# A change to a kernel

A Trainium2 kernel in raw Bass. Each change is traced through the code before it is run; then its result is given, and at the end why.

## The inputs

From the reference program:

~~~python
kernel_name = 'mk_seq_postln_d1_jaxref_r8_4600a5'
~~~

The reference program's inputs, by name, type and shape:

~~~text
L0_attn_x: float32 [4, 1024, 256]
L0_attn_wq: float32 [256, 2048]
L0_attn_wk: float32 [256, 512]
L0_attn_wv: float32 [256, 64]
L0_attn_wo: float32 [256, 256]
L0_ffn_in_gamma: float32 [256]
L0_ffn_in_beta: float32 [256]
L0_ffn_agg_w: float32 [256, 256]
L0_ffn_agg_b: float32 [256]
L0_ffn_pn_gamma: float32 [256]
L0_ffn_pn_beta: float32 [256]
L0_ffn_d1_w: float32 [256, 1024]
L0_ffn_d1_b: float32 [1024]
L0_ffn_d2_w: float32 [1024, 256]
L0_ffn_d2_b: float32 [256]
L0_ffn_bc_w: float32 [256, 256]
L0_ffn_bc_b: float32 [256]
L0_ffn_gate_w: float32 [256, 256]
L0_ffn_gate_b: float32 [256]
L0_ffn_out_gamma: float32 [256]
L0_ffn_out_beta: float32 [256]
~~~

## The kernel

This version passes the check below. Parts that the changes do not touch are left out, as marked.

~~~python
from contextlib import ExitStack
import concourse.bass as bass
from concourse import mybir
from concourse.alu_op_type import AluOpType as ALU
P = 128
D = 256
KT = D // P
SEQ, BATCH = 1024, 4
CHUNK = 512
NCH = SEQ * BATCH // CHUNK
NSTORE = BATCH
TILES = CHUNK // P
HEADS, GROUPS, REP = 16, 4, 4
DV = D // HEADS
VW = DV + 1
BLK, FRONT = 64, 32
NBLK = CHUNK // BLK
EXT = BLK + FRONT
KSPLIT = EXT + 3 * BLK
XW = EXT + CHUNK
KEYS = FRONT + 2 * BLK
H = 1024
HT = H // P
STEPS = 4
WPART, WV0, WV = (1 + REP) * P, (1 + REP) * P, GROUPS * DV
WALL = GROUPS * WPART + WV
WSTART = [0] + [WV + g * WPART for g in range(1, GROUPS)]
WEND = [WV + (g + 1) * WPART if g else WPART for g in range(GROUPS)]
EPS1, EPS2 = 1e-5, 1e-6
EPILOGUE = {(2, "A"): ["OT0"], (2, "B"): ["OP0"], (2, "C"): ["BN0"], (3, "A"): ["OT1"], (3, "B"): ["OP1"], (3, "C"): ["BN1"],
            (4, "A"): ["NM0"], (4, "B"): ["X1T0", "NM1"], (5, "A"): ["G0"], (5, "B"): ["X1T1"], (6, "A"): ["G1"]}
EPILOGUE_THOUGHT = EPILOGUE | {(3, "B"): ["OP1", "NM0"], (4, "A"): ["X1T0"], (4, "B"): ["G0", "NM1"], (5, "A"): ["X1T1"],
                               (5, "B"): ["G1"], (6, "A"): []}
PREPARE = {(11, "B"): ["XT0"], (12, "A"): ["XT1"], (12, "B"): ["XTE"]}
THOUGHT = [("TX", 0, (5, "B")), ("TM", 0, (5, "C")), ("TN", 0, (6, "A")), ("TA", 0, (6, "B")), ("TM", 1, (6, "C"))]
for n in range(STEPS):
    THOUGHT += [("TT", n, (7 + 2 * n, "A")), ("TH", n, (7 + 2 * n, "B")), ("TD", n, (8 + 2 * n, "A"))]
    THOUGHT += [("TM", n + 2, (8 + 2 * n, "B"))] if n < STEPS - 1 else []
THOUGHT += [("TU", 0, (14, "B")), ("TB0", 0, (15, "A")), ("TB1", 0, (15, "B"))]
PE_FED = ("V0", "V1", "OT0", "OT1", "X1T0", "X1T1", "XT0", "XT1", "XTE")
FINAL = ["FA0", "FA1", "FX0", "FB0", "FB1", "FX1", "FC0", "FC1", "FG0", "FG1", None, "FD0", "FD1", None, None, "FE0", "FE1"]
FINAL_SPREAD = FINAL[:8] + [None] * 7 + ["FG0", "FG1", None, "FD0", "FD1", None, None, "FE0", "FE1"]
FINAL_S, FINAL_E, FINAL_S3 = 0, 7, 12
MISC_JOBS = {"V0", "V1", "OT0", "OT1", "OP0", "OP1", "X1T0", "X1T1", "G0", "G1", "XT0", "XT1", "XTE", "TN", "TA", "TT", "TH", "TD", "TU", "TB0", "TB1"}
N_EPI, N_PREP, N_THOUGHT = 8, 3, sum(name in MISC_JOBS for name, _, _ in THOUGHT)
PROJECT = {(0, "A"): "K", (0, "B"): "E", (1, "A"): 0, (1, "B"): 1, (2, "A"): 2, (3, "A"): 3}
PROJECT_LAST = {(1, "A"): "K", (1, "B"): "E", (2, "A"): 0, (2, "B"): 1, (3, "A"): 2, (3, "B"): 3}
PJOBS = ["K", "E", 0, 1, 2, 3]
def plan(it, kind):
    steps = {(1, "A"): [("V0", it)], (1, "B"): [("V1", it)]}
    if kind == "first":
        steps[4, "C"], steps[5, "C"] = [("WH", 0)], [("WL", 0)]
    def add(at, names, arg):
        steps.setdefault(at, []).extend((n, arg) for n in names)
    if kind != "first":
        for at, names in (EPILOGUE_THOUGHT if kind == "thought" else EPILOGUE).items():
            add(at, names, it - 1)
    if kind == "thought":
        for name, n, at in THOUGHT:
            add(at, [name], n)
    if kind != "last":
        for at, names in PREPARE.items():
            add(at, names, it + 1)
    if kind in ("final", "last"):
        starts = [(FINAL_S, ("S", it - 5, (it - 5) * 2)), (FINAL_E, ("E", it - 1, (it - 5) * 2 + 1))]
        if kind == "last":
            starts.append((FINAL_S3, ("S", 3, 6)))
        for slot, arg in starts:
            for n, name in enumerate(FINAL_SPREAD if slot == FINAL_S else FINAL):
                at = (slot + n // 3, "ABC"[n % 3])
                if name and at[0] < 16:
                    add(at, [name], arg)
    if kind == "last":
        add((15, "B"), ["OT0"], it)
        add((15, "C"), ["OP0", "BN0"], it)
    return steps
def misc_base(it):
    if isinstance(it, int) and it == 0:
        return N_PREP
    return it * (2 + N_EPI + N_PREP) - N_EPI + N_PREP
def build(nc, x_steps, w_all, wo_t, gate_t, agg_t, bc_t, d1_t, d2_t, d1b_t, vec128, vec4, rope, mask_std,
          mask_edge, ident_bf, ident_f, out):
    f32, f32r, bf16 = mybir.dt.float32, mybir.dt.float32r, mybir.dt.bfloat16
    ACT = mybir.ActivationFunctionType
    AX = mybir.AxisListType
    ctx = ExitStack()
    with ctx:
        sb = lambda n, s, d=f32: ctx.enter_context(nc.sbuf_tensor(n, s, d))
        ps = lambda n, s: ctx.enter_context(nc.psum_tensor(n, s, f32))
        sem = lambda n: ctx.enter_context(nc.semaphore(n))
        w_hi, w_lo = sb("w_hi", [P, KT, WALL], f32r), sb("w_lo", [P, KT, WALL], f32r)
        og_hi, og_lo = sb("og_hi", [P, 2, KT, D], f32r), sb("og_lo", [P, 2, KT, D], f32r)
        agg_w, bc_w = sb("agg_w", [P, KT, D]), sb("bc_w", [P, KT, D])
        d1_w, d2_w, d1_b = sb("d1_w", [P, KT, H]), sb("d2_w", [P, HT, D]), sb("d1_b", [P, HT])
        v128, v4 = sb("v128", [P, 4, D]), sb("v4", [BATCH, 6, D])
        gate_b, out_gamma, out_beta, bc_b = (v128[:, n, :] for n in range(4))
        in_gamma, in_beta, agg_b, pn_gamma, pn_beta, d2_b = (v4[:, n, :] for n in range(6))
        rope_sb = sb("rope_sb", [P, 2, XW])
        std_sb, edge_sb = sb("std_sb", [P, 2 * BLK], bf16), sb("edge_sb", [P, 2, KEYS], bf16)
        id_bf, id_f = sb("id_bf", [P, P], bf16), sb("id_f", [P, P])
        x_in = sb("x_in", [P, 1 + TILES, D])
        wv_sb = sb("wv_sb", [P, KT, 2 * WV], f32r)
        v_low = sb("v_low", [P, 3, GROUPS, DV])
        x_hi, x_lo = sb("x_hi", [P, KT, XW], f32r), sb("x_lo", [P, KT, XW], f32r)
        rope_c, rope_s = sb("rope_c", [P, 2, CHUNK]), sb("rope_s", [P, 2, CHUNK])
        q_sb = sb("q_sb", [P, 2, 2, NBLK, P])
        k_ext, k_sb = sb("k_ext", [P, EXT]), sb("k_sb", [P, 2, NBLK, KEYS])
        v_sb, vf_sb = sb("v_sb", [P, NBLK, GROUPS, VW]), sb("vf_sb", [P, GROUPS, 4 * VW])
        neg_max = sb("neg_max", [P, 4, 2])
        prob = sb("prob", [P, 2, 4, KEYS])
        prob_f = sb("prob_f", [P, 2, 4, FRONT])
        prob_t = sb("prob_t", [P, 2, 5 * P])
        rcp, o_sb = sb("rcp", [P, 2, 4]), sb("o_sb", [P, NBLK, P])
        e_hi, e_lo = (sb(n, [P, KT, 2 * P], f32r) for n in ("e_hi", "e_lo"))
        y, x1, z = sb("y", [P, TILES, D]), sb("x1", [P, TILES, D]), sb("z", [P, TILES, D])
        og_w = x1[:, :, :].rearrange("p (a k) d -> p a k d", a=2)
        store = sb("store", [P, 2, NSTORE, TILES * D])
        stats, mv = sb("stats", [P, TILES, 6]), sb("mv", [P, TILES, 2])
        rstd, half_pow = sb("rstd", [P, 3, TILES]), sb("half_pow", [P, TILES])
        minus_one = sb("minus_one", [P, TILES])
        eps1, eps2 = sb("eps1", [P, TILES]), sb("eps2", [P, TILES])
        carry = sb("carry", [1, 1])
        f1 = d1_w[:, 0, :].rearrange("p (t d) -> p t d", t=TILES)
        f2 = d1_w[:, 1, :].rearrange("p (t d) -> p t d", t=TILES)
        f_x, f_o = d2_w[:, 0:TILES, :], d2_w[:, TILES:2 * TILES, :]
        fstats, fmv = sb("fstats", [P, TILES, 6]), sb("fmv", [P, TILES, 2])
        frstd = [sb(f"frstd{n}", [P, 3, TILES]) for n in range(2)]
        bc_sb = sb("bc_sb", [P, BATCH, D])
        last_x, th, tn = (bc_sb[0:BATCH, n, :] for n in range(3))
        tst, tmv, trs = sb("tst", [BATCH, 6]), sb("tmv", [BATCH, 2]), sb("trs", [BATCH, 2])
        t_t, hid, hid_g = sb("t_t", [P, KT, BATCH]), sb("hid", [P, HT, BATCH]), sb("hid_g", [P, HT, BATCH])
        stage_w = store[:, :, :, :].rearrange("p a n d -> p (a n d)")[:, 0:KT * WALL].rearrange("p (k n) -> p k n", k=KT)
        pj = [ps(f"pj{n}", [P, 512]) for n in range(2)]
        s_ps = [ps(f"s_ps{n}", [P, 512]) for n in range(2)]
        pt_ps, pf_ps = ps("pt_ps", [P, 512]), ps("pf_ps", [P, 512])
        pv_ps, misc = ps("pv_ps", [P, 512]), ps("misc", [P, 512])
        misc_bank, first_banks = misc, [misc, s_ps[0], s_ps[1]]
        v_ps = misc[:, 0:3 * 2 * WV].rearrange("p (t s g d) -> p t s g d", t=3, s=2, g=GROUPS)
        w_loaded, id_loaded, c_loaded, ffn_loaded = [sem(f"w_loaded{g}") for g in range(GROUPS)], sem("id_loaded"), sem("c_loaded"), sem("ffn_loaded")
        x_loaded, rope_loaded, edge_loaded, res_loaded = sem("x_loaded"), sem("rope_loaded"), sem("edge_loaded"), sem("res_loaded")
        const_step, const_set, hi_split, w_split = sem("const_step"), sem("const_set"), sem("hi_split"), [sem(f"w_split{g}") for g in range(GROUPS)]
        proj_done, rope_mul, rope_add, k_ready = sem("proj_done"), sem("rope_mul"), sem("rope_add"), sem("k_ready")
        s_done, max_done, exp_done = sem("s_done"), sem("max_done"), sem("exp_done")
        t_done, pt_ready, pv_done, rcp_done, o_ready, front_ready = sem("t_done"), sem("pt_ready"), sem("pv_done"), sem("rcp_done"), sem("o_ready"), sem("front_ready")
        misc_done, misc_read, xhi_ready = sem("misc_done"), sem("misc_read"), sem("xhi_ready")
        bn_done, mv_ready, ve_ready, rstd_ready, x1_ready = sem("bn_done"), sem("mv_ready"), sem("ve_ready"), sem("rstd_ready"), sem("x1_ready")
        tanh_ready, x1_stored, tail_x = sem("tanh_ready"), sem("x1_stored"), sem("tail_x")
        f_gated, f_sum, f_bn, f_mv, f_ve, f_rstd = sem("f_gated"), sem("f_sum"), sem("f_bn"), sem("f_mv"), sem("f_ve"), sem("f_rstd")
        f_norm, f_scaled, f_added, stored = sem("f_norm"), sem("f_scaled"), sem("f_added"), sem("stored")
        f_beta, f_out, v_low_ready = sem("f_beta"), sem("f_out"), sem("v_low_ready")
        og_split, og_ready, ehi_ready = sem("og_split"), sem("og_ready"), sem("ehi_ready")
        th_rows, th_mv, th_ve, th_rstd = sem("th_rows"), sem("th_mv"), sem("th_ve"), sem("th_rstd")
        th_link, gelu_ready = sem("th_link"), sem("gelu_ready")
        S_N, Q_N, P_N = 32, 16, 24
        P_FIRST = len(PJOBS)
        def thought_jobs(kind):
            return N_THOUGHT if kind in ("final", "last", "tail") else 0
        def walk(kind, it, place, state):
            for name, arg in state["steps"].get(place, []):
                idx = state["base"] + state["n"]
                if name in MISC_JOBS:
                    state["n"] += 1
                yield name, arg, idx
        def state_of(it, kind):
            return {"steps": plan(it, kind), "base": misc_base(it) + thought_jobs(kind), "n": 0}
        def columns(what):
            return {"K": (0, KSPLIT), "E": (KSPLIT, XW)}.get(what, (EXT, XW))
        def proj_at(g, j, place):
            table = PROJECT_LAST if g == 3 else PROJECT
            what = table.get((j, place))
            return None if what is None else (6 * g + PJOBS.index(what), what)
        def chunks(eng, body):
            body(0, "first")
            with eng.Fori(1, 4) as it:
                body(it, "store")
            body(4, "thought")
            with eng.Fori(5, 7) as it:
                body(it, "final")
            body(7, "last")
        s3, e7 = ("S", 3, 6), ("E", 7, 7)
        tail_plan = [("FD1", s3), ("OT1", 7), ("NM0", 7), ("FX0", e7), ("FE0", s3), ("OP1", 7), ("BN1", 7), ("X1T0", 7), ("NM1", 7), ("G0", 7), ("FE1", s3),
                     ("FX1", e7), ("X1T1", 7), ("FA0", e7), ("FB0", e7), ("G1", 7), ("FC0", e7), ("FA1", e7), ("FB1", e7)]
        tail_plan += [(n, e7) for n in ("FG0", "FD0", "FC1", "FG1", "FD1", "FE0", "FE1")]
        def tail_bank(name):
            return {"X1T0": s_ps[0], "X1T1": s_ps[1]}.get(name, misc)
        def tail_steps():
            idx = misc_base(7) + N_THOUGHT + 2 + N_EPI + 2
            for name, arg in tail_plan:
                yield name, arg, idx
                if name in MISC_JOBS:
                    idx += 1
        thought_over = misc_base(5) + N_THOUGHT
        def sources(src, n):
            if src == "S":
                at = bass.ds(n, 1)
                xs, ts = (store[:, k, at, :].rearrange("p a (t d) -> p (a t) d", t=TILES) for k in range(2))
                return xs, ts, bc_sb[:, at, :]
            return x1[:, :, :], z[:, :, :], bc_sb[:, bass.ds(n - NSTORE, 1), :]
        block = ctx.enter_context(nc.Block())
        @block.sync
        def _(sp):
            def load_x(n):
                sp.dma_start(x_in[0:EXT, 0, :], x_steps[bass.ds(n, 1), 0:EXT, :].rearrange("a p d -> (a p) d")).then_inc(x_loaded, 16)
                sp.dma_start(x_in[:, 1:, :], x_steps[bass.ds(n, 1), EXT:XW, :].rearrange("a (t p) d -> (a p) t d", p=P)).then_inc(x_loaded, 16)
            def load_rope(n, half):
                sp.dma_start(rope_sb[:], rope[bass.ds(half, 1)].rearrange("a p c n -> (a p) c n")).then_inc(rope_loaded, 16)
            def load_edge(half):
                sp.dma_start(edge_sb[:], mask_edge[bass.ds(half, 1)].rearrange("a p u n -> (a p) u n")).then_inc(edge_loaded, 16)
            def load_w(g):
                cols = slice(WSTART[g], WEND[g] if g else WPART + WV)
                sp.dma_start(stage_w[:, :, cols], w_all[:, :, cols]).then_inc(w_loaded[g], 16)
            sp.dma_start(id_f[:], ident_f).then_inc(id_loaded, 16)
            load_x(0)
            load_w(0)
            load_rope(0, 0)
            sp.dma_start(id_bf[:], ident_bf).then_inc(c_loaded, 16)
            sp.dma_start(std_sb[:], mask_std).then_inc(c_loaded, 16)
            load_edge(0)
            for g in range(1, GROUPS):
                load_w(g)
            for dst, src in ((og_w[:, 0, :, :], wo_t), (og_w[:, 1, :, :], gate_t), (agg_w[:], agg_t), (bc_w[:], bc_t), (d1_w[:], d1_t),
                             (d2_w[:], d2_t), (d1_b[:], d1b_t), (v128[:], vec128), (v4[:], vec4)):
                sp.dma_start(dst, src).then_inc(ffn_loaded, 16)
            def store_x1(n):
                sp.dma_start(store[:, 0, bass.ds(n, 1), :].rearrange("p a d -> p (a d)"), x1[:, :, :].rearrange("p t d -> p (t d)")).then_inc(x1_stored, 16)
            def output(n, fi):
                for a in range(2):
                    sp.wait_ge(f_out, 2 * fi + a + 2)
                    sp.dma_start(out[bass.ds(n, 1), a * 2 * P:(a + 1) * 2 * P].rearrange("a (t p) d -> (a p) t d", p=P),
                                 f_o[:, 2 * a:2 * a + 2, :]).then_inc(stored, 16)
            def body(it, kind):
                if kind != "last":
                    sp.wait_ge(misc_done, misc_base(it) + thought_jobs(kind))
                    load_x(it + 1)
                if kind != "first":
                    sp.wait_ge(x1_ready, it * 2)
                if kind in ("store", "thought"):
                    store_x1(it - 1)
                if kind == "thought":
                    sp.wait_ge(x1_stored, (BATCH - 1) * 16)
                    sp.dma_start(last_x[0:BATCH - 1], store[P - 1:P, 0, 0:BATCH - 1, (TILES - 1) * D:]).then_inc(tail_x, 16)
                    sp.dma_start(last_x[BATCH - 1:], x1[P - 1:P, TILES - 1, :]).then_inc(tail_x, 16)
                sp.dma_start(y[:], x_steps[bass.ds(it, 1), EXT:XW, :].rearrange("a (t p) d -> (a p) t d", p=P)).then_inc(res_loaded, 16)
                if kind in ("final", "last"):
                    output(it - 5, (it - 5) * 2)
                if kind != "last":
                    half = {"first": 0, "thought": 1, "final": 1}.get(kind)
                    nxt = half if half is not None else (it + 1) // NSTORE
                    sp.wait_ge(rope_mul, it * P_N + P_N)
                    load_rope(it + 1, nxt)
                if kind in ("final", "last"):
                    output(it - 1, (it - 5) * 2 + 1)
                if kind != "last":
                    sp.wait_ge(s_done, it * S_N + 3 * 8 + 2)
                    load_edge(nxt)
            chunks(sp, body)
            output(3, 6)
            output(7, 7)
            sp.wait_ge(stored, NCH * 32 + 16)
        @block.tensor
        def _(pe):
            mm = nc.tensor.matmul
            def split_mm(o, w, x):
                for k in range(KT):
                    for n, (a, b) in enumerate(((w_hi, x_hi), (w_hi, x_lo), (w_lo, x_hi))):
                        last = mm(o, w(a, k), x(b, k), start=(k == 0 and n == 0), stop=(k == KT - 1 and n == 2))
                return last
            def project(idx, g, what):
                if not (isinstance(idx, int) and idx < 2):
                    pe.wait_ge(rope_mul, idx - 1)
                bank = pj[PJOBS.index(what) % 2]
                col = WSTART[g] + (0 if what in ("K", "E") else (1 + what) * P)
                lo, hi = columns(what)
                split_mm(bank[:, 0:hi - lo], lambda a, k: a[:, k, col:col + P],
                         lambda b, k: b[:, k, lo:hi]).then_inc(proj_done, 1)
            def scores(it, g, j, pair):
                pe.wait_ge(rope_add, it * P_N + g * P_FIRST + 2 * pair + 4)
                if pair == 0:
                    pe.wait_ge(k_ready, it * GROUPS + g + 1)
                if not (isinstance(it, int) and it == 0 and g == 0 and j == 0):
                    pe.wait_ge(exp_done, it * S_N + g * 8 + 2 * j + pair - 1)
# ... lines 282 to 290 left out
                else:
                    last = mm(bank[:, :, FRONT:], id_bf[:], std_sb[:, None, :].broadcast_to([P, 2, 2 * BLK]), start=False, stop=True)
                last.then_inc(s_done, 1)
            def transposes(quad, par):
                pe.wait_ge(front_ready, quad + 1)
                if not (isinstance(quad, int) and quad == 0):
                    pe.wait_ge(pt_ready, quad)
                for n in range(4):
                    nc.tensor.transpose(pt_ps[:, n * P:(n + 1) * P], prob[:, par, n, FRONT:], id_f[:])
                nc.tensor.transpose(pf_ps[:, 0:P], prob_f[:, par, :, :].rearrange("p n k -> p (n k)"), id_f[:]).then_inc(t_done, 1)
            def values(quad, par, g, j):
                pe.wait_ge(pt_ready, quad + 1)
                if not (isinstance(quad, int) and quad == 0):
                    pe.wait_ge(o_ready, quad)
                mm(pv_ps[:, 0:4 * VW], prob_t[:, par, 4 * P:], vf_sb[:, g, :], start=True, stop=False)
                for n in range(4):
                    last = mm(pv_ps[:, n * VW:(n + 1) * VW], prob_t[:, par, n * P:(n + 1) * P],
                              v_sb[:, 2 * j + n % 2, g, :], start=False, stop=(n == 3))
                last.then_inc(pv_done, 1)
            def to_misc(idx):
                if not (isinstance(idx, int) and idx == 0):
                    pe.wait_ge(misc_read, idx)
            def step(name, arg, idx, misc=misc):
# ... lines 314 to 325 left out
                elif name in ("XT0", "XT1", "XTE"):
# ... lines 327 to 331 left out
                    else:
                        k = int(name[2])
                        for t in range(TILES):
                            last = nc.tensor.transpose(misc[:, t * P:(t + 1) * P], x_in[:, 1 + t, k * P:(k + 1) * P], id_f[:])
                elif name in ("OT0", "OT1"):
                    pe.wait_ge(o_ready, arg * Q_N + Q_N - 2 + 2 * int(name[2]))
                    for u in range(4):
                        last = nc.tensor.transpose(misc[:, u * P:(u + 1) * P], o_sb[:, 4 * int(name[2]) + u, :], id_f[:])
                elif name in ("OP0", "OP1", "G0", "G1"):
                    if name == "OP0":
                        pe.wait_ge(og_ready, 1)
                    w = 0 if name[0] == "O" else 1
                    for t in range(2):
                        last = split_mm(misc[:, t * D:(t + 1) * D], lambda a, k: (e_hi if a is w_hi else e_lo)[:, k, t * P:(t + 1) * P],
                                        lambda b, k: (og_hi if b is x_hi else og_lo)[:, w, k, :])
                elif name in ("X1T0", "X1T1"):
                    a = int(name[3])
                    pe.wait_ge(x1_ready, arg * 2 + a + 1)
# ... lines 350 to 383 left out
            def body(it, kind):
                st = state_of(it, kind)
                x_read = None
                for q in range(Q_N):
                    g, j = q // 4, q % 4
                    quad = it * Q_N + q
                    for pair, place in ((0, "A"), (1, "B")):
                        scores(it, g, j, pair)
                        if pair == 0 and (kind != "first" or q >= 2):
                            if q == 2:
                                pe.wait_ge(misc_read, st["base"] + 2)
                            values(quad - 2, q % 2, (q - 2) % Q_N // 4, (q - 2) % 4)
                        for name, arg, idx in walk(kind, it, (q, place), st):
                            step(name, arg, idx)
                            if name == "XTE":
                                x_read = idx + 1
                        p = proj_at(g, j, place)
                        if p and not (kind == "last" and g == 3):
                            if p[0] == 18:
                                pe.wait_ge(misc_read, x_read)
                            if kind == "first" and p[1] == "K" and g < GROUPS - 1:
                                pe.wait_ge(w_split[g + 1], 1)
                            project(P_FIRST + it * P_N + p[0], (g + 1) % 4, p[1])
                        if pair == 0 and (kind != "first" or q >= 1):
                            transposes(quad - 1, (q - 1) % 2)
                    for name, arg, idx in walk(kind, it, (q, "C"), st):
                        step(name, arg, idx)
                        if name == "XTE":
                            x_read = idx + 1
# ... lines 413 to 419 left out
        def _(dve):
            v = nc.vector
            def rotate(idx, what):
                dve.wait_ge(proj_done, idx + 1)
                if not (isinstance(idx, int) and idx < 2):
                    dve.wait_ge(rope_add, idx - 1)
                par = PJOBS.index(what) % 2
                lo, hi = columns(what)
                n, half = hi - lo, P // 2
                v.tensor_tensor(rope_c[:, par, 0:n], pj[par][:, 0:n], rope_sb[:, 0, lo:hi], ALU.mult)
                v.tensor_tensor(rope_s[half:P, par, 0:n], pj[par][0:half, 0:n], rope_sb[0:half, 1, lo:hi], ALU.mult)
                v.tensor_tensor(rope_s[0:half, par, 0:n], pj[par][half:P, 0:n], rope_sb[half:P, 1, lo:hi], ALU.mult).then_inc(rope_mul, 1)
            def row_max(idx, pair, slot):
                dve.wait_ge(s_done, idx + 1)
                v.tensor_reduce(out=neg_max[:, slot, :], in_=s_ps[pair][:, 0:2 * KEYS].rearrange("p (u n) -> p u n", u=2),
                                axis=AX.X, op=ALU.max, negate=True).then_inc(max_done, 1)
            def normalize(quad, par):
                dve.wait_ge(pv_done, quad + 1)
                units = pv_ps[:, 0:4 * VW].rearrange("p (n e) -> p n e", e=VW)
                v.reciprocal(rcp[:, par, :], units[:, :, DV]).then_inc(rcp_done, 1)
            def normalize_out(quad, par, g, j):
                dve.wait_ge(rcp_done, quad + 1)
                units = pv_ps[:, 0:4 * VW].rearrange("p (r u e) -> p r u e", r=2, e=VW)
                dst = o_sb[:, 2 * j:2 * j + 2, g * 2 * DV:(g + 1) * 2 * DV].rearrange("p u (r d) -> p r u d", r=2)
                v.tensor_tensor(dst, units[:, :, :, 0:DV], rcp[:, par, :].rearrange("p (r u) -> p r u", r=2)[:, :, :, None].broadcast_to([P, 2, 2, DV]),
                                ALU.mult).then_inc(o_ready, 1)
            def statistics(src, a, st, m, link, n, done):
                for t in (2 * a, 2 * a + 1):
                    last = v.bn_stats(st[:, t, :], src[:, t, :])
                last.then_inc(link, 1)
                dve.wait_ge(link, n + 1)
                v.memset(carry[:], 0.0)
                for t in (2 * a, 2 * a + 1):
                    last = v.bn_aggr(m[:, t, :], st[:, t, :])
                last.then_inc(done, 1)
            def th_norm(rows, gamma, n):
                v.bn_stats(tst[:], rows).then_inc(th_link, 1)
                chain()
                v.bn_aggr(tmv[:], tst[:]).then_inc(th_mv, 1)
                dve.wait_ge(th_mv, n + 1)
                v.scalar_tensor_tensor(out=tn, in0=rows, scalar=tmv[:, 0:1], in1=gamma, op0=ALU.subtract, op1=ALU.mult).then_inc(th_link, 1)
            links = [0]
            def chain():
                links[0] += 1
                dve.wait_ge(th_link, links[0])
            def step(name, arg, idx, misc=misc):
                if name in MISC_JOBS:
                    dve.wait_ge(misc_done, idx + 1)
                if name in ("V0", "V1"):
                    a = int(name[1])
                    if a == 0:
                        if not (isinstance(arg, int) and arg == 0):
                            dve.wait_ge(pv_done, arg * Q_N)
                        else:
                            dve.wait_ge(const_set, 1)
                    half = P // 2
                    def values_to(dst, rows, tiles):
                        return v.tensor_tensor(dst, v_ps[rows, tiles, 0], v_low[rows, tiles, :, :], ALU.add)
                    dve.wait_ge(v_low_ready, arg * 2 + a + 1)
                    values_to(v_sb[:, 4 * a + 1:4 * a + 4:2, :, 0:DV], slice(0, P), slice(0, 2))
                    values_to(v_sb[half:P, 4 * a:4 * a + 4:2, :, 0:DV], slice(0, half), slice(0, 2))
                    if a == 0:
                        values_to(v_sb[0:half, 2:5:2, :, 0:DV], slice(half, P), slice(0, 2))
                        values_to(v_sb[0:half, 0, :, 0:DV], slice(0, half), 2)
                        for n in range(4):
                            last = values_to(vf_sb[n * FRONT:(n + 1) * FRONT, :, n * VW:n * VW + DV], slice(BLK, EXT), 2)
                    else:
                        last = values_to(v_sb[0:half, 6, :, 0:DV], slice(half, P), 0)
                    last.then_inc(misc_read, 1)
                elif name in ("XT0", "XT1", "XTE"):
                    dve.wait_ge(xhi_ready, arg * 3 + ("XT0", "XT1", "XTE").index(name) + 1)
                    if name == "XTE":
                        dst, hi, src = x_lo[:, :, 0:EXT], x_hi[:, :, 0:EXT], misc[:, 0:KT * EXT].rearrange("p (k n) -> p k n", k=KT)
                    else:
                        k = int(name[2])
                        dst, hi, src = x_lo[:, k, EXT:], x_hi[:, k, EXT:], misc[:, :]
                    v.tensor_tensor(dst, src, hi.bitcast(f32), ALU.subtract).then_inc(misc_read, 1)
                elif name in ("OT0", "OT1", "X1T0", "X1T1"):
                    a = int(name[-1])
                    dve.wait_ge(ehi_ready, arg * 4 + a + (1 if name[0] == "O" else 3))
                    lo, hi, src = e_lo[:, :, :], e_hi[:, :, :].bitcast(f32), misc[:, :].rearrange("p (k n) -> p k n", k=KT)
                    if name[0] == "O":
                        src = misc[:, :].rearrange("p (u h q) -> p h u q", u=4, h=2)
                        lo, hi = (x.rearrange("p h (u q) -> p h u q", u=4) for x in (lo, hi))
                    v.tensor_tensor(lo, src, hi, ALU.subtract).then_inc(misc_read, 1)
                elif name in ("OP0", "OP1"):
                    a = int(name[2])
                    if a == 0:
                        dve.wait_ge(res_loaded, arg * 16 + 16)
                    v.tensor_tensor(y[:, 2 * a:2 * a + 2, :], misc[:, :].rearrange("p (t d) -> p t d", t=2), y[:, 2 * a:2 * a + 2, :], ALU.add).then_inc(misc_read, 1)
                    last_res[a] = idx + 1
                elif name in ("BN0", "BN1"):
                    a = int(name[2])
                    dve.wait_ge(misc_read, last_res[a])
                    statistics(y, a, stats, mv, bn_done, arg * 2 + a, mv_ready)
                elif name in ("G0", "G1"):
                    a = int(name[1])
                    if a == 0:
                        free_z(arg)
                    v.tensor_tensor(z[:, 2 * a:2 * a + 2, :], misc[:, :].rearrange("p (t d) -> p t d", t=2),
                                    gate_b[:, None, :].broadcast_to([P, 2, D]), ALU.add).then_inc(misc_read, 1)
                elif name[0] == "F":
                    final(name, *arg)
                elif name[0] == "T":
                    thought(name, arg, idx)
            last_res = [0, 0]
            state = {"kind": None}
            def free_z(arg):
                if isinstance(arg, int) and arg == 0:
                    return
                dve.wait_ge(tanh_ready, arg * 2)
                if state["kind"] not in ("store", "thought"):
                    dve.wait_ge(f_gated, (arg - NSTORE) * 4 + 1)
            def final(name, src, n, fi):
                xs, ts, b = sources(src, n)
                if name[1] not in "ABGD":
                    return
                a = int(name[2])
                tiles = slice(2 * a, 2 * a + 2)
                if name[1] == "A":
                    dve.wait_ge(tanh_ready, n * 2 + (a + 1 if src == "E" else 2))
                    dve.wait_ge(misc_read, thought_over)
                    v.scalar_tensor_tensor(out=f1[:, tiles, :], in0=ts[:, tiles, :], scalar=1.0, in1=b.broadcast_to([P, 2, D]), op0=ALU.add, op1=ALU.mult).then_inc(f_gated, 1)
                    if state["kind"] == "tail":
                        dve.wait_ge(f_gated, 2 * fi + a + 2)
                        v.tensor_tensor(f1[:, tiles, :], f1[:, tiles, :], xs[:, tiles, :], ALU.add).then_inc(f_sum, 1)
                elif name[1] == "G":
                    dve.wait_ge(f_norm, 2 * fi + a + 1)
                    v.tensor_tensor(f2[:, tiles, :], f2[:, tiles, :], out_gamma[:, None, :].broadcast_to([P, 2, D]), ALU.mult).then_inc(f_scaled, 1)
                    if state["kind"] == "tail":
                        dve.wait_ge(f_beta, 2 * fi + a + 1)
                        dve.wait_ge(f_scaled, 2 * fi + a + 1)
                        v.tensor_tensor(f2[:, tiles, :], f2[:, tiles, :], f_x[:, tiles, :], ALU.add).then_inc(f_added, 1)
                elif name[1] == "B":
                    dve.wait_ge(f_sum, 2 * fi + a + 1)
                    statistics(f1, a, fstats, fmv, f_bn, 4 * fi + a, f_mv)
                else:
                    dve.wait_ge(f_added, 2 * fi + a + 2)
                    statistics(f2, a, fstats, fmv, f_bn, 4 * fi + 2 + a, f_mv)
            def thought(name, n, idx):
                rows = misc[0:BATCH, 0:D]
                if name == "TX":
                    dve.wait_ge(ffn_loaded, 144)
                    v.tensor_scalar(out=bc_b, in0=bc_b, scalar1=0.5, scalar2=None, op0=ALU.mult).then_inc(th_link, 1)
                    chain()
                    dve.wait_ge(tail_x, 32)
                    th_norm(last_x, in_gamma, 0)
                elif name == "TM":
                    chain()
                    dve.wait_ge(th_rstd, n + 1)
                    v.scalar_tensor_tensor(out=tn, in0=tn, scalar=trs[:, 1:2], in1=in_beta if n == 0 else pn_beta, op0=ALU.mult, op1=ALU.add).then_inc(th_rows, 1)
                elif name in ("TN", "TT", "TU"):
                    v.tensor_copy(t_t[:, :, :], misc[:, 0:KT * BATCH].rearrange("p (k b) -> p k b", k=KT)).then_inc(misc_read, 1)
                elif name == "TA":
                    v.tensor_tensor(th, rows, agg_b, ALU.add).then_inc(misc_read, 1)
                    dve.wait_ge(misc_read, idx + 1)
                    th_norm(th, pn_gamma, 1)
                elif name == "TH":
                    v.tensor_tensor(hid[:], misc[:, 0:HT * BATCH].rearrange("p (m b) -> p m b", m=HT), d1_b[:, :, None].broadcast_to([P, HT, BATCH]), ALU.add).then_inc(misc_read, 1)
                elif name == "TD":
                    v.tensor_tensor(tn, rows, d2_b, ALU.add).then_inc(misc_read, 1)
                    dve.wait_ge(misc_read, idx + 1)
                    last = v.tensor_tensor(th, th, tn, ALU.add)
                    if n < STEPS - 1:
                        last.then_inc(th_link, 1)
                        chain()
                        th_norm(th, pn_gamma, 2 + n)
                    else:
                        last.then_inc(th_rows, 1)
                else:
                    a = int(name[2])
                    v.scalar_tensor_tensor(out=bc_sb[:, 2 * a:2 * a + 2, :], in0=misc[:, :].rearrange("p (b d) -> p b d", b=2), scalar=0.5,
                                           in1=bc_b[:, None, :].broadcast_to([P, 2, D]), op0=ALU.mult, op1=ALU.add).then_inc(misc_read, 1)
            v.memset(vf_sb[:], 0.0).then_inc(const_step, 1)
            dve.wait_ge(const_step, 1)
            for n in range(4):
                v.memset(vf_sb[n * FRONT:(n + 1) * FRONT, :, n * VW + DV:(n + 1) * VW], 1.0)
            v.memset(eps1[:], EPS1)
            v.memset(eps2[:], EPS2)
            v.memset(frstd[0][:], 0.0).then_inc(f_gated, 1)
            v.memset(half_pow[:], -0.5).then_inc(f_added, 1)
            v.memset(minus_one[:], -1.0).then_inc(f_out, 1)
            v.memset(carry[:], 0.0).then_inc(stored, 16)
            v.memset(v_sb[:, :, :, DV:VW], 1.0).then_inc(const_set, 1)
            def low_part(g):
                dve.wait_ge(hi_split, g + 1)
                cols = slice(WSTART[g], WEND[g])
                if g == 0:
                    v.tensor_tensor(wv_sb[:, :, WV:], stage_w[:, :, WV0:WV0 + WV], wv_sb[:, :, 0:WV].bitcast(f32), ALU.subtract)
                v.tensor_tensor(w_lo[:, :, cols], stage_w[:, :, cols], w_hi[:, :, cols].bitcast(f32), ALU.subtract).then_inc(w_split[g], 1)
            for n, name in enumerate(("XT0", "XT1", "XTE")):
                step(name, 0, n, first_banks[n])
            low_part(0)
            dve.wait_ge(rope_loaded, 16)
            for n, what in enumerate(PJOBS):
                rotate(n, what)
                if what == "E":
                    low_part(1)
            def body(it, kind):
                state["kind"] = kind
                st = state_of(it, kind)
                for q in range(Q_N):
                    g, j = q // 4, q % 4
                    quad = it * Q_N + q
                    for pair, place in ((0, "A"), (1, "B")):
                        row_max(it * S_N + q * 2 + pair, pair, (q * 2 + pair) % 4)
                        if pair == 0 and (kind != "first" or q >= 2):
                            normalize(quad - 2, q % 2)
                            if q in (2, 4) and kind != "first":
                                dve.wait_ge(misc_done, st["base"] + 1 + q)
                            normalize_out(quad - 2, q % 2, (q - 2) % Q_N // 4, (q - 2) % 4)
                        for name, arg, idx in walk(kind, it, (q, place), st):
                            step(name, arg, idx)
                        p = proj_at(g, j, place)
                        if p and not (kind == "last" and g == 3):
                            if p[0] == 18:
                                dve.wait_ge(rope_loaded, it * 16 + 32)
                            rotate(P_FIRST + it * P_N + p[0], p[1])
                    for name, arg, idx in walk(kind, it, (q, "C"), st):
                        step(name, arg, idx)
            chunks(dve, body)
            state["kind"] = "tail"
            for n in (2, 1):
                normalize(NCH * Q_N - n, n % 2)
                normalize_out(NCH * Q_N - n, n % 2, 3, 4 - n)
            for name, arg, idx in tail_steps():
                step(name, arg, idx, tail_bank(name))
        @block.scalar
        def _(act):
            sc = nc.scalar
            def exps(quad, q, pair):
                idx = 2 * quad + pair
                act.wait_ge(max_done, idx + 1)
                if not (isinstance(quad, int) and quad < 2):
                    act.wait_ge(t_done, quad - 1)
                for u in range(2):
                    last = sc.activation(prob[:, q % 2, 2 * pair + u, :], s_ps[pair][:, u * KEYS:(u + 1) * KEYS], ACT.Exp,
                                         bias=neg_max[:, (q * 2 + pair) % 4, u:u + 1], scale=1.0)
                last.then_inc(exp_done, 1)
            def gather_front(quad, q):
                act.wait_ge(exp_done, 2 * quad + 2)
                sc.copy(prob_f[:, q % 2, :, :], prob[:, q % 2, :, 0:FRONT]).then_inc(front_ready, 1)
            def copy_transposed(quad, par):
                act.wait_ge(t_done, quad + 1)
                if not (isinstance(quad, int) and quad < 2):
                    act.wait_ge(pv_done, quad - 1)
                sc.copy(prob_t[:, par, 0:4 * P], pt_ps[:, :])
                sc.copy(prob_t[:, par, 4 * P:], pf_ps[:, 0:P]).then_inc(pt_ready, 1)
            def spread_keys(stage, par):
                act.wait_ge(rope_add, stage * P_FIRST + 2)
                sc.copy(k_sb[:, par, 0, FRONT:FRONT + BLK], k_ext[:, 0:BLK])
                sc.copy(k_sb[:, par, 1:, FRONT:FRONT + BLK], k_sb[:, par, 0:NBLK - 1, FRONT + BLK:])
                sc.copy(k_sb[:, par, :, 0:FRONT], k_ext[:, None, BLK:].broadcast_to([P, NBLK, FRONT])).then_inc(k_ready, 1)
            def apply_norm(dst, src, a, work, done):
                for t in (2 * a, 2 * a + 1):
                    last = sc.activation(dst[:, t, :], src[:, t, :], ACT.Identity, bias=work[:, 2, t:t + 1], scale=work[:, 1, t:t + 1])
                last.then_inc(done, 1)
            def free_x1(arg, kind):
                if kind in ("store", "thought"):
                    act.wait_ge(x1_stored, arg * 16)
                else:
                    act.wait_ge(x1_stored, NSTORE * 16)
                    act.wait_ge(f_added, (arg - NSTORE) * 4 + 1)
            def step(name, arg, idx, kind, misc=misc):
# ... lines 684 to 688 left out
                if name in ("XT0", "XT1", "XTE"):
# ... lines 690 to 693 left out
                    else:
                        sc.copy(x_hi[:, int(name[2]), EXT:], misc[:, :]).then_inc(xhi_ready, 1)
                elif name in ("OT0", "OT1"):
                    a = int(name[2])
                    dst = e_hi[:, :, :].rearrange("p h (u q) -> p h u q", u=4)
                    sc.copy(dst, misc[:, :].rearrange("p (u h q) -> p h u q", u=4, h=2)).then_inc(ehi_ready, 1)
                elif name in ("X1T0", "X1T1"):
                    a = int(name[3])
                    sc.copy(e_hi[:, :, :], misc[:, :].rearrange("p (k n) -> p k n", k=KT)).then_inc(ehi_ready, 1)
                elif name == "WH":
                    act.wait_ge(ffn_loaded, 144)
                    sc.copy(og_hi[:], og_w).then_inc(og_split, 1)
                elif name in ("NM0", "NM1"):
                    a = int(name[2])
                    act.wait_ge(rstd_ready, arg * 2 + a + 1)
                    if a == 0 and not (isinstance(arg, int) and arg == 0):
                        free_x1(arg, kind)
                    apply_norm(x1, y, a, rstd, x1_ready)
                elif name in ("G0", "G1"):
                    act.wait_ge(misc_read, idx + 1)
                    a = int(name[1])
                    src = z[:, 2 * a:2 * a + 2, :].rearrange("p t d -> p (t d)")
                    dst = src
                    if kind in ("store", "thought"):
                        dst = store[:, 1, bass.ds(arg, 1), a * 2 * D:(a + 1) * 2 * D].rearrange("p a d -> p (a d)")
                    sc.activation(dst, src, ACT.Tanh, scale=0.5).then_inc(tanh_ready, 1)
                elif name == "TH":
                    act.wait_ge(misc_read, idx + 1)
                    sc.activation(hid_g[:], hid[:], ACT.Gelu).then_inc(gelu_ready, 1)
                elif name in ("FC0", "FC1"):
                    a = int(name[2])
                    act.wait_ge(f_rstd, 4 * arg[2] + a + 1)
                    act.wait_ge(f_out, 2 * arg[2] + 1)
                    apply_norm(f2, f1, a, frstd[0], f_norm)
                elif name in ("FE0", "FE1"):
                    a = int(name[2])
                    fi = arg[2]
# ... lines 731 to 734 left out
            def high_part(g):
                act.wait_ge(w_loaded[g], 16)
                cols = slice(WSTART[g], WEND[g])
                if g == 0:
                    sc.copy(wv_sb[:, :, 0:WV], stage_w[:, :, WV0:WV0 + WV])
                sc.copy(w_hi[:, :, cols], stage_w[:, :, cols]).then_inc(hi_split, 1)
# ... lines 741 to 745 left out
            def body(it, kind):
                st = state_of(it, kind)
                for q in range(Q_N):
                    g, j = q // 4, q % 4
                    quad = it * Q_N + q
                    for pair, place in ((0, "A"), (1, "B")):
                        copies = [s for s in walk(kind, it, (q, place), st)]
                        early = [s for s in copies if pair == 1 and s[0] in PE_FED]
                        for name, arg, idx in early:
                            step(name, arg, idx, kind)
                        exps(quad, q, pair)
                        if pair == 1:
                            gather_front(quad, q)
                        for name, arg, idx in copies:
                            if (name, arg, idx) not in early:
                                step(name, arg, idx, kind)
                        if pair == 0 and not (kind == "first" and q == 0):
                            copy_transposed(quad - 1, (q - 1) % 2)
                        if place == "A" and j > 0:
                            p = proj_at(g, j - 1, "B")
                            if p and p[1] == "E" and not (kind == "last" and g == 3):
                                spread_keys(it * GROUPS + g + 1, (g + 1) % 2)
                    for name, arg, idx in walk(kind, it, (q, "C"), st):
                        step(name, arg, idx, kind)
            chunks(act, body)
            copy_transposed(NCH * Q_N - 1, 1)
            for name, arg, idx in tail_steps():
                step(name, arg, idx, "tail", tail_bank(name))
        @block.gpsimd
        def _(pool):
# ... lines 776 to 795 left out
            def inverse_root(m, a, work, eps, ve, n, done):
                h = slice(2 * a, 2 * a + 2)
                gp.tensor_tensor(work[:, 0, h], m[:, h, 1], eps[:, h], ALU.add).then_inc(ve, 1)
                gp.tensor_tensor(work[:, 2, h], m[:, h, 0], minus_one[:, h], ALU.mult).then_inc(ve, 1)
                pool.wait_ge(ve, 3 * n + 2)
                gp.tensor_tensor(work[:, 1, h], work[:, 0, h], half_pow[:, h], ALU.pow).then_inc(ve, 1)
                pool.wait_ge(ve, 3 * n + 3)
                gp.tensor_tensor(work[:, 2, h], work[:, 2, h], work[:, 1, h], ALU.mult).then_inc(done, 1)
            def th_inverse_root(n):
                pool.wait_ge(th_mv, n + 1)
                gp.tensor_tensor(trs[:, 0:1], tmv[:, 1:2], eps2[0:BATCH, 0:1], ALU.add).then_inc(th_ve, 1)
                pool.wait_ge(th_ve, n + 1)
                gp.tensor_tensor(trs[:, 1:2], trs[:, 0:1], half_pow[0:BATCH, 0:1], ALU.pow).then_inc(th_rstd, 1)
            def step(name, arg, idx):
                if name == "WL":
                    pool.wait_ge(og_split, 1)
                    gp.tensor_tensor(og_lo[:], og_w, og_hi[:].bitcast(f32), ALU.subtract).then_inc(og_ready, 1)
                elif name in ("BN0", "BN1"):
                    a = int(name[2])
                    pool.wait_ge(mv_ready, arg * 2 + a + 1)
# ... lines 816 to 818 left out
                elif name[0] == "F":
                    src, n, fi = arg
                    xs, _, _ = sources(src, n)
                    a = int(name[2])
                    if isinstance(fi, int) and fi == NCH - 1 and name[1] in "AG":
                        return
                    tiles = slice(2 * a, 2 * a + 2)
                    if name[1] == "A":
                        pool.wait_ge(f_gated, 2 * fi + a + 2)
                        if src == "S":
                            pool.wait_ge(x1_stored, n * 16 + 16)
                        gp.tensor_tensor(f1[:, tiles, :], f1[:, tiles, :], xs[:, tiles, :], ALU.add).then_inc(f_sum, 1)
                    elif name[1] == "X":
                        if src == "E":
                            pool.wait_ge(x1_ready, n * 2 + a + 1)
                        gp.tensor_tensor(f_x[:, tiles, :], xs[:, tiles, :], out_beta[:, None, :].broadcast_to([P, 2, D]), ALU.add).then_inc(f_beta, 1)
                    elif name[1] in "BD":
                        first = name[1] == "B"
# ... lines 837 to 850 left out
            def body(it, kind):
                st = state_of(it, kind)
                for q in range(Q_N):
                    g, j = q // 4, q % 4
                    for place in "ABC":
                        for name, arg, idx in walk(kind, it, (q, place), st):
                            step(name, arg, idx)
                        p = proj_at(g, j, place)
                        if p and not (kind == "last" and g == 3):
                            add(it * GROUPS + g + 1, (g + 1) % 2, p[1])
# ... lines 861 to 863 left out
def kernel(**inputs):
# ... lines 865 to 871 left out
    def split_rows(w, tiles):
        return np.ascontiguousarray(w.reshape(tiles, P, -1).transpose(1, 0, 2))
    x = a["L0_attn_x"]
    steps = []
    for it in range(NCH):
# ... lines 877 to 900 left out
    NEG = -1e30
    i, k = np.arange(BLK)[:, None], np.arange(2 * BLK)[None, :]
    std = np.where((k > i) & (k <= i + BLK), 0.0, NEG)
    edge = np.zeros((2, BLK, 2, KEYS))
    edge[:, :, :, FRONT:] = std[:, None, :]
    edge[1, :, 0, :FRONT + BLK] = NEG
    edge[1, :, 1, :FRONT] = np.where(np.arange(FRONT)[None, :] <= i, 0.0, NEG)
    std2, edge2 = np.concatenate([std, std]).astype(bf), np.concatenate([edge, edge], axis=1).astype(bf)
    vec = lambda names, n: np.ascontiguousarray(np.broadcast_to(np.stack([a["L0_ffn_" + x] for x in names]), (n, len(names), D)))
# ... lines 910 to 919 left out
    args = [nc.dram_tensor(n, v.shape, mybir.dt.from_np(v.dtype), kind="ExternalInput").ap() for n, v in arrays.items()]
    out = nc.dram_tensor("out", (NCH, CHUNK, D), mybir.dt.float32, kind="ExternalOutput").ap()
# ... lines 922 to 926 left out
~~~

## The check

Each version is built for the chip and then run in the instruction-level simulator with its race detector on. The run must end, and the outputs must be finite and agree with the reference within bounds. A version can fail by a data race, a semaphore race, a deadlock, NaN or inf, wrong values, a read of memory that it has not written, or a refusal by the build. The simulator fills memory that was never written with NaN and refuses most reads of bytes that still belong to an earlier tile.

## Change 1, to the kernel above

~~~diff
--- before.py
+++ after.py
@@ -39,8 +39,8 @@
 THOUGHT += [("TU", 0, (14, "B")), ("TB0", 0, (15, "A")), ("TB1", 0, (15, "B"))]
 PE_FED = ("V0", "V1", "OT0", "OT1", "X1T0", "X1T1", "XT0", "XT1", "XTE")
 FINAL = ["FA0", "FA1", "FX0", "FB0", "FB1", "FX1", "FC0", "FC1", "FG0", "FG1", None, "FD0", "FD1", None, None, "FE0", "FE1"]
-FINAL_SPREAD = FINAL[:8] + [None] * 7 + ["FG0", "FG1", None, "FD0", "FD1", None, None, "FE0", "FE1"]
-FINAL_S, FINAL_E, FINAL_S3 = 0, 7, 12
+FINAL_SPREAD = FINAL[:6] + [None] * 5 + ["FC0", None, None, "FC1", None, "FG0", "FG1", "FD0", "FD1", None, None, "FE0", "FE1"]
+FINAL_S, FINAL_E, FINAL_S3 = 0, 7, 13
 MISC_JOBS = {"V0", "V1", "OT0", "OT1", "OP0", "OP1", "X1T0", "X1T1", "G0", "G1", "XT0", "XT1", "XTE", "TN", "TA", "TT", "TH", "TD", "TU", "TB0", "TB1"}
 N_EPI, N_PREP, N_THOUGHT = 8, 3, sum(name in MISC_JOBS for name, _, _ in THOUGHT)
 PROJECT = {(0, "A"): "K", (0, "B"): "E", (1, "A"): 0, (1, "B"): 1, (2, "A"): 2, (3, "A"): 3}
@@ -178,7 +178,7 @@
                 body(it, "final")
             body(7, "last")
         s3, e7 = ("S", 3, 6), ("E", 7, 7)
-        tail_plan = [("FD1", s3), ("OT1", 7), ("NM0", 7), ("FX0", e7), ("FE0", s3), ("OP1", 7), ("BN1", 7), ("X1T0", 7), ("NM1", 7), ("G0", 7), ("FE1", s3),
+        tail_plan = [("FG1", s3), ("FD0", s3), ("OT1", 7), ("NM0", 7), ("FX0", e7), ("FD1", s3), ("OP1", 7), ("FE0", s3), ("BN1", 7), ("X1T0", 7), ("NM1", 7), ("G0", 7), ("FE1", s3),
                      ("FX1", e7), ("X1T1", 7), ("FA0", e7), ("FB0", e7), ("G1", 7), ("FC0", e7), ("FA1", e7), ("FB1", e7)]
         tail_plan += [(n, e7) for n in ("FG0", "FD0", "FC1", "FG1", "FD1", "FE0", "FE1")]
         def tail_bank(name):
~~~

### Trace

1. Hunks, in order.
   - `FINAL_SPREAD`: the S chain in kinds final and last moves FC0, FC1, FG0 and FG1. This touches f1, f2, f_x and frstd, and f_rstd, f_norm, f_scaled and f_added.
   - `FINAL_S3` goes from 12 to 13: the chain ("S", 3, 6) in kind last starts one slot later.
   - `tail_plan` gains ("FG1", s3) and ("FD0", s3) at its head, and FD1 and FE0 of s3 move later in it.

2. Spread positions, with n//3 as the slot. FA0 FA1 FX0 sit at slot 0 and FB0 FB1 FX1 at slot 1. FC0 is at n=11, place (3,C); FC1 at 14, (4,C); FG0 at 16, (5,B); FG1 at 17, (5,C). FD0 is at 18, (6,A); FD1 at 19, (6,B); FE0 at 22, (7,B); FE1 at 23, (7,C). Both FD and FE keep their old places. The list has 24 entries with every name once, so each chain still makes two increments per link.

3. Could the later FC read f1 after the E chain has overwritten it? E's FA0 is at (7,A) on the vector queue. The vector engine first passes FD1 of S at (6,B), which holds `dve.wait_ge(f_added, 2 * fi + a + 2)`. That count needs FG1, whose vector part waits `f_norm, 2 * fi + a + 1`, incremented by FC1's last activation. FC has therefore finished reading f1 when FA0 is issued. FC is also gated by `f_rstd, 4 * arg[2] + a + 1`, so moving it later loses no producer.

4. Kind last with start 13 uses FINAL. FA0 is at (13,A), FA1 (13,B), FX0 (13,C), FB0 (14,A), FB1 (14,B), FX1 (14,C), FC0 (15,A), FC1 (15,B) and FG0 (15,C). FG1 would be at slot 16 and is cut by `at[0] < 16`, with FD0, FD1, FE0 and FE1. The tail supplies exactly those five, so no name is missing or doubled in the plan. E's chain from slot 7 ends with FE0 at (12,A) and FE1 at (12,B), before FA0 of S3.

5. Who performs FG1 of s3 now that it is in the tail? Before the change it ran at (15,A), in the body, with `state["kind"]` equal to "last". The vector engine now sets `state["kind"] = "tail"` before walking `tail_steps()`. Its G branch scales f2[:, 2:4] by out_gamma and increments f_scaled. The test `if state["kind"] == "tail"` then holds, so it waits f_beta >= 14 and f_scaled >= 14 and runs `v.tensor_tensor(f2[:, tiles, :], f2[:, tiles, :], f_x[:, tiles, :], ALU.add).then_inc(f_added, 1)`.

6. Does GpSimd stand aside for this job? Its guard is `if isinstance(fi, int) and fi == NCH - 1 and name[1] in "AG": return`. NCH is 1024*4/512 = 8, so it returns only for fi = 7. Here fi = 6, and the step goes on. GpSimd's own G branch and its tail loop lie in left-out lines. The guard shows that GpSimd handles G for other fi. In the body kinds no printed vector line increments f_added for FG, though FD waits on it; that addition therefore belongs to GpSimd. Every G entry of the old tail had fi = 7, where guard and tail test agreed. The new entry separates them.

7. Values for the pair. The initial increment on f_added is 1, and fi 0..5 bring 12, giving 13. FG0 of s3 in the body makes 14. FG1 of s3 then has two adders, the vector engine and GpSimd, both released by the scaling at f_scaled = 14. Each reads and writes f2[:, 2:4], and no printed wait of the vector add names a completion on GpSimd's FG1. The Trainium skill says engines run their own instruction streams and synchronize only through semaphores. The two accesses are unordered.

8. Consequences on the count: f_added reaches 16 where 15 is due. FD1 of s3 waits 2*6+1+2 = 15, which either increment can meet. Later FD0 of fi 7 waits 16, already met before its own FG0. Even one after the other, the adds would put out_beta plus x in twice. All this follows the doubled access.

9. Other tail places, briefly. FX0 of e7 writes f_x[:, 0:2], whereas FG1 reads tiles 2:4. FD0 of s3 waits f_added >= 14, reached by FG0 in the body. FG1 waits f_norm >= 14, supplied by FC1 at (15,B). No cycle shows in the printed waits.

10. Weighing: the schedule moves in steps 2 to 4 hold. The fault is the doubled FG1 addition in the tail. It is met first as two engines updating f2[:, 2:4] without order; the ambiguous f_added wait and the wrong sums follow. The part resting on hidden text is GpSimd's G branch, inferred from the guard and from the counts. The forecast is a data race.

Verdict before the run: it fails with a data race (chance of passing: 4 in 100).

### Result

The version failed with a semaphore race.

~~~text
SemaphoreRace: DVE (I-6615) waits for semaphore $150 f_added >= 14, which can be met by Pool (I-9501) (incremented it to 14) and also by DVE (I-6613) (incremented it to 15): on hardware the wait may pass after either.
~~~

## Trying a fix

Steps 5 to 8 found it. The wait at 14 is FD0 of s3 on DVE; I-6613 is DVE's extra FG1 add, reaching 15, and Pool's I-9501 is likely FG0's add. The vector test must select only fi 7, as Pool's guard does, leaving FG1 to Pool.

~~~diff
--- before.py
+++ after.py
@@ -547,5 +547,5 @@
                     dve.wait_ge(f_norm, 2 * fi + a + 1)
                     v.tensor_tensor(f2[:, tiles, :], f2[:, tiles, :], out_gamma[:, None, :].broadcast_to([P, 2, D]), ALU.mult).then_inc(f_scaled, 1)
-                    if state["kind"] == "tail":
+                    if state["kind"] == "tail" and fi == NCH - 1:
                         dve.wait_ge(f_beta, 2 * fi + a + 1)
                         dve.wait_ge(f_scaled, 2 * fi + a + 1)
~~~

With fi 6 excluded, only Pool likely adds FG1 of s3. Its increment to 15 follows its FG0 increment to 14, so FD0's wait is safe and FD1's 15 is exact. FX1 of e7 overwrites f_x later on Pool, behind Pool's FD1 of s3, whose wait on f_mv is met only after the vector engine has passed f_added >= 15. Tail FA entries all have fi 7, so their test needs no change. The main risk is Pool's unprinted G branch and tail loop; no cycle shows in the printed waits. Chance of passing: 90 in 100.

The patched version passed the check.

The pass bears out the likely reading that GpSimd's left-out G branch and tail loop do the remaining addition. It does not test the double update of f2[:, 2:4] apart from the wait, and the patched version was not run on a chip. The patch cures the fault and gives up no part of the change. The A branch still tests only `state["kind"] == "tail"`; it would need the same test if an s3 FA moved there.

## Why change 1 failed

The rule that decides the case comes from the message: a wait that either of two unordered increments can meet does not show which one happened. An uncounted increment is safe when it is ordered after the wait, or after the increments that the wait counted. The vector FG1 addition was neither, since it precedes the wait in the vector queue and none of its own waits covers GpSimd's FG0 addition.

Before the change, FG1 of s3 ran in the body with `state["kind"]` equal to "last". The vector engine then only scaled, and both additions for fi 6 likely stood in GpSimd's queue, in order.

The results on a chip could be wrong. The Trainium skill's overview says engines synchronize only through semaphores, so FD0 could read f2[:, 0:2] unfinished; and the doubled addition, if GpSimd adds for fi 6 in its left-out lines as the guard suggests, can corrupt f2[:, 2:4] (not run).

The trace in hindsight. Step 9 went wrong: "FD0 of s3 waits f_added >= 14, reached by FG0 in the body." It assumed that 14 could come only from FG0. Step 7 had just found a vector increment outside GpSimd's queue; the printed FG branch waits only f_norm, f_beta and f_scaled before it, none of which shows that GpSimd's FG0 addition is done. Asking which increments can be the fourteenth would have shown the semaphore race.

Steps 5 to 7 reached the doubled addition correctly, and their counts of 13 and 14 hold. Step 8 saw an ambiguous wait, but only at 15, and missed the first one at 14, so "Steps 5 to 8 found it" in the fix holds for the doubled addition alone. Step 10 then wrongly forecast a data race: it ranked the unordered updates of f2[:, 2:4] ahead of all waits, without comparing which the checker meets first. That double update is a likely second fault; the message does not name it, and the patched version lacks it because the vector engine no longer adds for fi 6.

To carry over. When a job moves into a phase where another engine takes over part of its work, compare both engines' guards for that job's arguments. Then, for each wait on the shared counter, list every increment that could supply its value, starting with the earliest wait; one that is ordered after the wait, or after the increments that the wait counts, is safe.
